# Three-layer compressed interaction network with embedding gathers and a top MLP

A Trainium2 kernel in raw Bass, and a series of changes to it. Each change is traced through the code, then its result is given.

The kernel processes 512 samples in four blocks, each split into four chunks of four tiles, and each tile steps through ten field groups. The gpsimd engine gathers embeddings into `emb` and folds products, the tensor engine does the transposes and matmuls, and the scalar and vector engines share the draining of the PSUM banks. Values are split into a high and a low part to keep precision in the matmuls of the reduced format. The bank `misc` is shared by transposes, `x0t` and the third layer's z matrices, in the order that `USES` lists. Every order between engines comes from counting semaphores, and a small MLP runs after the last block.

## The inputs

The reference program's inputs, by name, type and shape:

~~~text
dense_ctx: float32 [512, 16]
ids: int32 [512, 39]
tbl_0: float32 [125000, 16]
tbl_1: float32 [1000, 16]
tbl_2: float32 [1000, 16]
tbl_3: float32 [1250, 16]
tbl_4: float32 [1250, 16]
tbl_5: float32 [1000, 16]
tbl_6: float32 [125000, 16]
tbl_7: float32 [125000, 16]
tbl_8: float32 [1250, 16]
tbl_9: float32 [1250, 16]
tbl_10: float32 [12500, 16]
tbl_11: float32 [1000, 16]
tbl_12: float32 [12500, 16]
tbl_13: float32 [125000, 16]
tbl_14: float32 [1250, 16]
tbl_15: float32 [1250, 16]
tbl_16: float32 [1000, 16]
tbl_17: float32 [1250, 16]
tbl_18: float32 [125000, 16]
tbl_19: float32 [1000, 16]
tbl_20: float32 [1000, 16]
tbl_21: float32 [1000, 16]
tbl_22: float32 [12500, 16]
tbl_23: float32 [1250, 16]
tbl_24: float32 [1250, 16]
tbl_25: float32 [1250, 16]
tbl_26: float32 [125000, 16]
tbl_27: float32 [1250, 16]
tbl_28: float32 [1000, 16]
tbl_29: float32 [125000, 16]
tbl_30: float32 [125000, 16]
tbl_31: float32 [12500, 16]
tbl_32: float32 [12500, 16]
tbl_33: float32 [1250, 16]
tbl_34: float32 [125000, 16]
tbl_35: float32 [1250, 16]
tbl_36: float32 [1000, 16]
tbl_37: float32 [1000, 16]
tbl_38: float32 [12500, 16]
W_top1: float32 [400, 512]
b_top1: float32 [512]
W_top2: float32 [512, 256]
b_top2: float32 [256]
W_top3: float32 [256, 1]
L0_rec_f0: float32 [1521, 128]
L0_rec_f1: float32 [4992, 128]
L0_rec_f2: float32 [4992, 128]
~~~

## The kernel

This version passes the check below.

~~~python
import numpy as np
import concourse.bass as bass
from concourse import mybir
from contextlib import ExitStack
B, F, D, M = 512, 39, 16, 128
P = 128
BLOCKS = B // P
TB = P // D
CHUNKS = 4
TILES = 4
CPOS = TILES * P
CB = TILES * TB
LO = 64
KX = LO + F
SH = 3
NT = 7
NSHIFT = (F + 1) // 2
PR = SH * F
FG = 4
NG = 10
ZF = TB * F
ZC = ZF + TB
PAD = 2 * TB
H1, H2 = 512, 256
DC = 16
def fields(g):
    return range(FG * g, min(FG * (g + 1), F))
ACT_GROUPS = [g for g in range(NG) if g % 2 == 0]
DVE_GROUPS = [g for g in range(NG) if g % 2 == 1]
NA, ND = len(ACT_GROUPS), len(DVE_GROUPS)
DVE_FIELDS = sum(len(fields(g)) for g in DVE_GROUPS)
FOLDS = NA
SLOTS = TILES * NG
Z_G = 2
COMBINE_G = 8
T_SLOT = {(2, 27): 0, (2, 35): 1, (2, 39): 2, (3, 5): 3}
X0T_SLOT = 9
REP_SLOT = 10
ROLL_SLOT = {11 + 5 * t // 2: t for t in range(NT)}
L0_SLOT = {15 + 5 * t // 2: t for t in range(NT)}
X1_SLOT = 32
EARLY = 11
def slots_back(k, n, back):
    return divmod(k * SLOTS + n - back, SLOTS)
def program(nc, ids, tables, w0a, w0b, w1, w2, wt1, bt1, wt2, bt2, wt3, ctx_t, sel_d, selt_d, ident_d, mask_d, out):
    f32 = mybir.dt.float32
    f32r = mybir.dt.float32r
    i32 = mybir.dt.int32
    ALU = mybir.AluOpType
    ACT = mybir.ActivationFunctionType
    AX = mybir.AxisListType
    stack = ExitStack()
    with stack:
        def sb(name, shape, dt=f32):
            return stack.enter_context(nc.sbuf_tensor(name, shape, dt))
        def pb(name):
            return stack.enter_context(nc.psum_tensor(name, [P, 512], f32))
        def sem(name):
            return stack.enter_context(nc.semaphore(name))
        w1h = sb("w1h", [P, F, M], f32r)
        w1l = sb("w1l", [P, F, M], f32r)
        w2s = sb("w2s", [P, F, M])
        z_all = sb("z_all", [P, F, PAD + B])
        w1raw = z_all[:, :, :].rearrange("p f b -> p (f b)")[:, 0:F * M]
        w0braw = z_all[0:PR, :, :].rearrange("p f b -> p (f b)")[:, F * M:F * M + NT * M]
        selraw = z_all[0:KX, :, :].rearrange("p f b -> p (f b)")[:, 7000:7000 + (NT + 1) * PR]
        seltraw = z_all[0:KX, :, :].rearrange("p f b -> p (f b)")[:, 8000:8000 + F + 1]
        w0s = sb("w0s", [PR, NT, M])
        x1h = sb("x1h", [P, 2, CPOS], f32r)
        x1l = sb("x1l", [P, 2, CPOS], f32r)
        xs = sb("xs", [P, P, D], f32r)
        sel = sb("sel", [KX, NT + 1, PR], f32r)
        selt = sb("selt", [KX, F + 1], f32r)
        ident = sb("ident", [P, P])
        mask = sb("mask", [P, TB])
        bdiag = sb("bdiag", [P, TILES, ZC])
        x0t = sb("x0t", [P, 2, TILES, F + 1])
        cur1 = sb("cur1", [P, TILES, M])
        acc = sb("acc", [P, 2, 2, M])
        fold = sb("fold", [P, 2, FG * M])
        out0 = sb("out0", [P, B])
        out1 = sb("out1", [P, PAD + B])
        idx = sb("idx", [P, F], i32)
        b1c = sb("b1c", [P, H1 // P])
        b2c = sb("b2c", [P, H2 // P])
        w3c = sb("w3c", [P, H2 // P])
        ctx_sb = sb("ctx_sb", [DC, B])
        yrow = sb("yrow", [1, B])
        arena = sb("arena", [P, 22528 // 4])
        prod = arena[:, 0:2560].rearrange("p (s f m) -> p s f m", s=5, f=FG)
        rep = arena[0:PR, 2560:3072]
        z = arena[0:PR, 3072:4608].rearrange("p (s n) -> p s n", s=3)
        emb = arena[:, 4608:4608 + F * D].rearrange("p (f d) -> p f d", d=D)
        wt1_sb = arena[:, 0:2048].rearrange("p (k n) -> p k n", k=4)
        wt2_sb = arena[:, 2048:3072].rearrange("p (k n) -> p k n", k=4)
        h1 = arena[:, 3072:5120].rearrange("p (k n) -> p k n", k=4)
        out2 = arena[:, 5120:5632]
        h2 = fold
        ya = [pb("ya0"), pb("ya1")]
        yd = [pb("yd0"), pb("yd1")]
        roll = [pb("roll0"), pb("roll1")]
        c0 = pb("c0")
        misc = pb("misc")
        first_banks = [ya[0], yd[0], ya[1], yd[1]]
        idx_in = sem("idx_in")
        const_in = sem("const_in")
        w1_in = sem("w1_in")
        late_in = sem("late_in")
        mlp_in = sem("mlp_in")
        emb_in = sem("emb_in")
        out_done = sem("out_done")
        pads_zero = sem("pads_zero")
        startup = sem("startup")
        sel_ready = sem("sel_ready")
        w0_ready = sem("w0_ready")
        w1h_ready = sem("w1h_ready")
        w1l_ready = sem("w1l_ready")
        emb_used = sem("emb_used")
        t_start = sem("t_start")
        misc_full = sem("misc_full")
        misc_free = sem("misc_free")
        xs_hi = sem("xs_hi")
        xs_ready = sem("xs_ready")
        x0t_ready = sem("x0t_ready")
        rep_full = sem("rep_full")
        rep_ready = sem("rep_ready")
        roll_full = sem("roll_full")
        z_ready = sem("z_ready")
        l0_done = sem("l0_done")
        x1_hi = sem("x1_hi")
        x1_ready = sem("x1_ready")
        ya_full = sem("ya_full")
        yd_full = sem("yd_full")
        prod_ready = sem("prod_ready")
        acc_step = sem("acc_step")
        fold_step = sem("fold_step")
        bdiag_ready = sem("bdiag_ready")
        half_step = sem("half_step")
        cur1_ready = sem("cur1_ready")
        z_in = sem("z_in")
        o2_full = sem("o2_full")
        o2_ready = sem("o2_ready")
        h1_full = sem("h1_full")
        h1_ready = sem("h1_ready")
        h2_full = sem("h2_full")
        h2_ready = sem("h2_ready")
        y_full = sem("y_full")
        y_ready = sem("y_ready")
        block = stack.enter_context(nc.Block())
        def uses(last):
            order = []
            for k in range(CHUNKS):
                for n in range(SLOTS):
                    if n % NG == Z_G:
                        order.append(("z", k, n // NG))
                    if (k, n) in T_SLOT and not last:
                        order.append(("t", T_SLOT[k, n]))
                    if n == X0T_SLOT and not (last and k == CHUNKS - 1):
                        order.append(("x0t", k))
            return {what: n for n, what in enumerate(order)}
        USES = {False: uses(False), True: uses(True)}
        def misc_use(bt, last, *what):
            return bt * len(USES[False]) + (5 + USES[last][what])
        FLUSH = misc_use(BLOCKS - 1, True, "z", CHUNKS - 1, TILES - 1) + 1
        @block.sync
        def _(sp):
            sp.dma_start(idx[:], ids[0:P, :]).then_inc(idx_in, 16)
            sp.dma_start(selraw, sel_d).then_inc(const_in, 16)
            sp.dma_start(seltraw, selt_d).then_inc(const_in, 16)
            sp.dma_start(ident[:], ident_d).then_inc(const_in, 16)
            sp.dma_start(mask[:], mask_d).then_inc(const_in, 16)
            sp.dma_start(w0s[:].rearrange("p t m -> p (t m)"), w0a).then_inc(const_in, 16)
            sp.dma_start(w0braw, w0b).then_inc(const_in, 16)
            sp.dma_start(w1raw.rearrange("p (f m) -> p f m", m=M), w1.rearrange("(f g) m -> g f m", g=M)).then_inc(w1_in, 16)
            sp.dma_start(w2s[:], w2.rearrange("(f g) m -> g f m", g=M)).then_inc(late_in, 16)
            sp.dma_start(b1c[:], bt1).then_inc(late_in, 16)
            sp.dma_start(b2c[:], bt2).then_inc(late_in, 16)
            sp.dma_start(w3c[:], wt3).then_inc(late_in, 16)
            sp.dma_start(ctx_sb[:], ctx_t).then_inc(late_in, 16)
            with sp.Fori(0, BLOCKS - 1) as bt:
                sp.wait_ge(emb_in, bt * (16 * F) + 16 * F)
                sp.dma_start(idx[:], ids[bass.ds(bt * P + P, P), :]).then_inc(idx_in, 16)
            sp.wait_ge(cur1_ready, BLOCKS * 16 + 2)
            sp.wait_ge(x1_ready, BLOCKS * CHUNKS)
            sp.dma_start(wt1_sb[:, 0:3, :], wt1[0:3 * P, :].rearrange("(k p) n -> p k n", p=P)).then_inc(mlp_in, 16)
            sp.dma_start(wt1_sb[0:DC, 3, :], wt1[3 * P:3 * P + DC, :]).then_inc(mlp_in, 16)
            sp.dma_start(wt2_sb, wt2.rearrange("(k p) n -> p k n", p=P)).then_inc(mlp_in, 16)
            sp.wait_ge(y_ready, 1)
            sp.dma_start(out.rearrange("b o -> o b"), yrow[:]).then_inc(out_done, 16)
            sp.wait_ge(out_done, 16)
        @block.gpsimd
        def _(pool):
            def gather(f):
                nc.gpsimd.indirect_dma_start(emb[:, f, :], None, tables[f],
                                             bass.IndirectOffsetOnAxis(ap=idx[:, f:f + 1], axis=0)).then_inc(emb_in, 16)
            nc.gpsimd.memset(xs[32:LO, :, :].bitcast(f32), 0.0).then_inc(pads_zero, 1)
            pool.wait_ge(idx_in, 16)
            for f in range(F):
                gather(f)
            pool.wait_ge(idx_in, 32)
            pool.wait_ge(emb_used, 1)
            for f in range(EARLY):
                gather(f)
            def tile_sum(tau, q, extra):
                s = q % 2
                total = fold[:, s, :]
                base = (tau + 1) * FOLDS
                def group(j):
                    return prod[:, j, :, :].rearrange("p f m -> p (f m)")
                pool.wait_ge(prod_ready, tau * NA + 4)
                pool.wait_ge(cur1_ready, tau + 1)
                nc.gpsimd.tensor_tensor(total, group(0), group(1), ALU.add).then_inc(fold_step, 1)
                extra()
                for j in range(2, NA):
                    pool.wait_ge(prod_ready, tau * NA + j + 3)
                    pool.wait_ge(fold_step, base + j - 1)
                    nc.gpsimd.tensor_tensor(total, total, group(j), ALU.add).then_inc(fold_step, 1)
                    extra()
                pool.wait_ge(fold_step, base + NA - 1)
                nc.gpsimd.tensor_tensor(fold[:, s, 0:2 * M], fold[:, s, 0:2 * M], fold[:, s, 2 * M:4 * M],
                                        ALU.add).then_inc(fold_step, 1)
            def block_body(bt, following):
                rest = list(range(EARLY, F)) if following > 0 else []
                early = list(range(EARLY)) if following > 1 else []
                for t in range(CHUNKS * TILES):
                    if t == 13 and early:
                        pool.wait_ge(idx_in, bt * 16 + 48)
                        pool.wait_ge(emb_used, bt + 2)
                        rest = early
                    def extra():
                        if rest:
                            gather(rest.pop(0))
                    tile_sum(bt * 16 + t, t % TILES, extra)
            with pool.Fori(0, BLOCKS - 2) as bt:
                block_body(bt, 2)
            block_body(BLOCKS - 2, 1)
            block_body(BLOCKS - 1, 0)
        @block.scalar
        def _(act):
            act.sem_inc(misc_free, 1)
            act.sem_inc(prod_ready, 2)
            act.wait_ge(const_in, 16 * 6)
            nc.scalar.activation(sel[:].rearrange("p t r -> p (t r)"), selraw, ACT.Copy).then_inc(sel_ready, 1)
            nc.scalar.activation(selt[:], seltraw, ACT.Copy).then_inc(sel_ready, 1)
            act.wait_ge(w1_in, 16)
            nc.scalar.activation(w1h[:].rearrange("p f m -> p (f m)"), w1raw, ACT.Copy).then_inc(w1h_ready, 1)
            def t_hi(use, j, bank=misc):
                act.wait_ge(misc_full, use + 1)
                act.wait_ge(pads_zero, 1)
                nc.scalar.activation(xs[0:F, :, 4 * j:4 * j + 4], bank[0:F, :].rearrange("p (d b) -> p b d", d=4), ACT.Copy)\
                    .then_inc(xs_hi, 1)
            def x0t_out(c, par, use, first=False):
                act.wait_ge(misc_full, use + 1)
                if not first:
                    act.wait_ge(acc_step, c * (TILES * DVE_FIELDS) + (1 - TILES) * DVE_FIELDS)
                nc.scalar.activation(x0t[:, par, :, :].rearrange("p q f -> p (q f)"), misc[:, 0:TILES * (F + 1)],
                                     ACT.Copy).then_inc(x0t_ready, 1)
                act.wait_ge(x0t_ready, c + 1)
                act.sem_inc(misc_free, 1)
            def rep_out(c):
                act.wait_ge(rep_full, c + 1)
                act.wait_ge(z_ready, c * NT)
                nc.scalar.activation(rep, roll[0][0:PR, :], ACT.Copy).then_inc(rep_ready, 1)
            def x1_hi_out(c, par):
                act.wait_ge(l0_done, c * NT + NT)
                nc.scalar.activation(x1h[:, par, :], c0[:], ACT.Copy).then_inc(x1_hi, 1)
            def z_out(col, use, cnt):
                act.wait_ge(misc_full, use + 1)
                nc.scalar.activation(z_all[:, :, bass.ds(col, TB)].rearrange("p f b -> p b f"),
                                     misc[:, 0:ZF].rearrange("p (b f) -> p b f", f=F), ACT.Copy).then_inc(z_in, 1)
                nc.scalar.activation(out1[:, bass.ds(col, TB)], misc[:, ZF:ZC], ACT.Copy).then_inc(z_in, 1)
                act.wait_ge(z_in, cnt)
                act.sem_inc(misc_free, 1)
            def products(tau, k, q, j):
                g = ACT_GROUPS[j]
                n = tau * NA + j
                bank = ya[(q * NA + j) % 2]
                act.wait_ge(ya_full, n + 1)
                act.wait_ge(fold_step, tau * FOLDS + max(j, 1))
                for i, f in enumerate(fields(g)):
                    last = nc.scalar.activation(prod[:, j, i, :], bank[:, i * M:(i + 1) * M], ACT.Copy,
                                                scale=x0t[:, k % 2, q, f:f + 1])
                last.then_inc(prod_ready, 1)
            for j in range(4):
                t_hi(j, j, first_banks[j])
            x0t_out(0, 0, 4, first=True)
            rep_out(0)
            x1_hi_out(0, 0)
            def block_body(bt, last):
                for k in range(CHUNKS):
                    ahead = not (last and k == CHUNKS - 1)
                    c = bt * CHUNKS + k
                    par = (k + 1) % 2
                    for n in range(SLOTS):
                        q, g = divmod(n, NG)
                        tau = bt * 16 + (k * TILES + q)
                        if g == Z_G + 1:
                            z_out(bt * P + (k * TILES + q) * TB, misc_use(bt, last, "z", k, q), tau * 2 + 2)
                        if not last and slots_back(k, n, 1) in T_SLOT:
                            j = T_SLOT[slots_back(k, n, 1)]
                            t_hi(misc_use(bt, last, "t", j), j)
                        if ahead and n == X0T_SLOT + 1:
                            x0t_out(c + 1, par, misc_use(bt, last, "x0t", k))
                        if ahead and n == REP_SLOT + 1:
                            rep_out(c + 1)
                        if ahead and n == X1_SLOT:
                            x1_hi_out(c + 1, par)
                        if g in ACT_GROUPS:
                            products(tau, k, q, ACT_GROUPS.index(g))
            with act.Fori(0, BLOCKS - 1) as bt:
                block_body(bt, False)
            block_body(BLOCKS - 1, True)
            for i in range(2):
                z_out(B + i * TB, FLUSH + i, 2 * (BLOCKS * 16 + 1 + i))
            act.wait_ge(late_in, 16 * 5)
            for i in range(H1 // P):
                act.wait_ge(h1_full, i + 1)
                nc.scalar.activation(h1[:, i, :], [ya[0], yd[0], ya[1], yd[1]][i][:], ACT.Relu, bias=b1c[:, i:i + 1])\
                    .then_inc(h1_ready, 1)
            for i in range(H2 // P):
                act.wait_ge(h2_full, i + 1)
                nc.scalar.activation(h2[:, i, :], roll[i][:], ACT.Relu, bias=b2c[:, i:i + 1]).then_inc(h2_ready, 1)
        @block.vector
        def _(dve):
            nc.vector.memset(cur1[:, 2:4, :], 0.0).then_inc(startup, 1)
            nc.vector.memset(acc[:, 1, :, :], 0.0).then_inc(startup, 1)
            nc.vector.memset(fold[:, 1, 0:2 * M], 0.0).then_inc(startup, 1)
            nc.vector.memset(bdiag[:, 2:4, :], 0.0).then_inc(startup, 1)
            dve.wait_ge(startup, 4)
            dve.sem_inc(cur1_ready, 1)
            dve.sem_inc(fold_step, FOLDS)
            dve.sem_inc(acc_step, DVE_FIELDS)
            dve.sem_inc(bdiag_ready, 2)
            dve.wait_ge(const_in, 16 * 6)
            for q in range(TILES):
                nc.vector.tensor_copy(bdiag[:, q, ZF:ZC], mask[:]).then_inc(startup, 1)
            nc.vector.tensor_tensor(w0s[:].rearrange("p t m -> p (t m)"), w0s[:].rearrange("p t m -> p (t m)"), w0braw,
                                    ALU.add).then_inc(w0_ready, 1)
            dve.wait_ge(w1h_ready, 1)
            nc.vector.tensor_tensor(w1l[:].rearrange("p f m -> p (f m)"), w1raw,
                                    w1h[:].rearrange("p f m -> p (f m)").bitcast(f32), ALU.subtract).then_inc(w1l_ready, 1)
            def t_lo(n, j, bank=misc):
                dve.wait_ge(xs_hi, n)
                nc.vector.tensor_tensor(xs[LO:KX, :, 4 * j:4 * j + 4], bank[0:F, :].rearrange("p (d b) -> p b d", d=4),
                                        xs[0:F, :, 4 * j:4 * j + 4].bitcast(f32), ALU.subtract).then_inc(xs_ready, 1)
                dve.wait_ge(xs_ready, n)
                dve.sem_inc(misc_free, 1)
            def pair_products(c, t):
                dve.wait_ge(rep_ready, c + 1)
                dve.wait_ge(roll_full, c * NT + t + 1)
                if t >= 3:
                    dve.wait_ge(l0_done, c * NT + t - 2)
                nc.vector.tensor_tensor(z[:, t % 3, :], roll[(t + 1) % 2][0:PR, :], rep, ALU.mult).then_inc(z_ready, 1)
            def x1_lo_out(c, par, sample):
                dve.wait_ge(x1_hi, c + 1)
                nc.vector.tensor_tensor(x1l[:, par, :], c0[:], x1h[:, par, :].bitcast(f32), ALU.subtract)
                nc.vector.tensor_reduce(out0[:, bass.ds(sample, CB)], c0[:].rearrange("p (b d) -> p b d", d=D),
                                        AX.X, ALU.add).then_inc(x1_ready, 1)
            def combine(tau, q):
                dve.wait_ge(fold_step, (tau + 2) * FOLDS)
                dve.wait_ge(acc_step, (tau + 2) * DVE_FIELDS)
                both = acc[:, q % 2, :, :]
                nc.vector.tensor_tensor(both.rearrange("p c m -> p (c m)"), both.rearrange("p c m -> p (c m)"),
                                        fold[:, q % 2, 0:2 * M], ALU.add).then_inc(half_step, 1)
                dve.wait_ge(half_step, tau + 2)
                nc.vector.tensor_tensor(cur1[:, q, :], both[:, 0, :], both[:, 1, :], ALU.add).then_inc(cur1_ready, 1)
            def make_bdiag(c, tau, k, q):
                dve.wait_ge(x0t_ready, c + 1)
                xt = x0t[:, k % 2, q, 0:F].unsqueeze(1).broadcast_to([P, TB, F])
                mk = mask[:].unsqueeze(2).broadcast_to([P, TB, F])
                nc.vector.tensor_tensor(bdiag[:, q, 0:ZF].rearrange("p (b f) -> p b f", f=F), xt, mk, ALU.mult)\
                    .then_inc(bdiag_ready, 1)
            def accumulate(tau, k, q, j):
                g = DVE_GROUPS[j]
                n = tau * ND + j
                bank = yd[(q * ND + j) % 2]
                step = (tau + 1) * DVE_FIELDS + (fields(g)[0] - FG * (j + 1))
                dve.wait_ge(yd_full, n + 1)
                for i, f in enumerate(fields(g)):
                    s = x0t[:, k % 2, q, f:f + 1]
                    y = bank[:, i * M:(i + 1) * M]
                    a = acc[:, q % 2, i % 2, :]
                    if j == 0 and i < 2:
                        last = nc.vector.tensor_scalar(a, y, s, None, ALU.mult)
                    else:
                        dve.wait_ge(acc_step, step + i - 1)
                        last = nc.vector.scalar_tensor_tensor(out=a, in0=y, scalar=s, in1=a, op0=ALU.mult, op1=ALU.add)
                    last.then_inc(acc_step, 1)
            for j in range(4):
                t_lo(j + 1, j, first_banks[j])
            for t in range(NT):
                pair_products(0, t)
            x1_lo_out(0, 0, 0)
            def block_body(bt, last):
                for k in range(CHUNKS):
                    ahead = not (last and k == CHUNKS - 1)
                    c = bt * CHUNKS + k
                    for n in range(SLOTS):
                        q, g = divmod(n, NG)
                        tau = bt * 16 + (k * TILES + q)
                        if g == 0:
                            dve.wait_ge(z_in, tau * 2)
                            make_bdiag(c, tau, k, q)
                        if g == COMBINE_G:
                            combine(tau - 1, (q - 1) % TILES)
                        if not last and slots_back(k, n, 2) in T_SLOT:
                            j = T_SLOT[slots_back(k, n, 2)]
                            t_lo(bt * 4 + 4 + j + 1, j)
                        if ahead and n - 2 in ROLL_SLOT:
                            pair_products(c + 1, ROLL_SLOT[n - 2])
                        if ahead and n == X1_SLOT + 1:
                            x1_lo_out(c + 1, (k + 1) % 2, bt * P + (k + 1) * CB)
                        if g in DVE_GROUPS:
                            accumulate(tau, k, q, DVE_GROUPS.index(g))
            with dve.Fori(0, BLOCKS - 1) as bt:
                block_body(bt, False)
            block_body(BLOCKS - 1, True)
            combine(BLOCKS * 16 - 1, 3)
            dve.wait_ge(o2_full, 1)
            nc.vector.tensor_copy(out2, c0[:]).then_inc(o2_ready, 1)
            dve.wait_ge(y_full, 1)
            nc.vector.tensor_copy(yrow[:], misc[0:1, :]).then_inc(y_ready, 1)
        @block.tensor
        def _(pe):
            mm = nc.tensor.matmul
            def transpose_embeddings(j, bank):
                for i in range(4):
                    d = 4 * j + i
                    last = nc.tensor.transpose(bank[0:F, i * P:(i + 1) * P], emb[:, :, d], ident[:])
                last.then_inc(misc_full, 1)
            def x0t_mm(bt1, k, use):
                pe.wait_ge(xs_ready, bt1 * 4 + 4)
                pe.wait_ge(misc_free, use + 1)
                xv = xs[0:KX, :, :].rearrange("p b d -> p (b d)")
                for q in range(TILES):
                    last = mm(misc[:, q * (F + 1):(q + 1) * (F + 1)], xv[:, k * CPOS + q * P:k * CPOS + (q + 1) * P],
                              selt[:], start=True, stop=True)
                last.then_inc(misc_full, 1)
            def select_mm(bank, s, k):
                xv = xs[0:KX, :, :].rearrange("p b d -> p (b d)")
                return mm(bank[0:PR, :], sel[:, s, :], xv[:, k * CPOS:(k + 1) * CPOS], start=True, stop=True)
            def rep_mm(c, k):
                pe.wait_ge(z_ready, c * NT)
                select_mm(roll[0], NT, k).then_inc(rep_full, 1)
            def roll_mm(c, t, k):
                if t == 1:
                    pe.wait_ge(rep_ready, c + 1)
                if t >= 2:
                    pe.wait_ge(z_ready, c * NT + t - 1)
                select_mm(roll[(t + 1) % 2], t, k).then_inc(roll_full, 1)
            def l0_mm(c, t):
                if t == 0:
                    pe.wait_ge(x1_ready, c)
                pe.wait_ge(z_ready, c * NT + t + 1)
                mm(c0[:], w0s[:, t, :], z[:, t % 3, :], start=(t == 0), stop=(t == NT - 1)).then_inc(l0_done, 1)
            def l1_mm(tau, k, q, g):
                f0, nf = fields(g)[0], len(fields(g))
                par = k % 2
                hi = x1h[:, par, q * P:(q + 1) * P]
                lo = x1l[:, par, q * P:(q + 1) * P]
                wh = w1h[:, f0:f0 + nf, :].rearrange("p f m -> p (f m)")
                wl = w1l[:, f0:f0 + nf, :].rearrange("p f m -> p (f m)")
                if g in ACT_GROUPS:
                    j = ACT_GROUPS.index(g)
                    bank, full, n = ya[(q * NA + j) % 2], ya_full, tau * NA + j
                    pe.wait_ge(prod_ready, n + 1)
                else:
                    j = DVE_GROUPS.index(g)
                    bank, full, n = yd[(q * ND + j) % 2], yd_full, tau * ND + j
                    done = sum(len(fields(x)) for x in DVE_GROUPS[:j - 1]) if j else -len(fields(DVE_GROUPS[-1]))
                    pe.wait_ge(acc_step, (tau + 1) * DVE_FIELDS + done)
                o = bank[:, 0:nf * M]
                mm(o, hi, wh, start=True, stop=False)
                mm(o, hi, wl, start=False, stop=False)
                mm(o, lo, wh, start=False, stop=True).then_inc(full, 1)
            def z_mm(slot, q, use):
                pe.wait_ge(misc_free, use + 1)
                pe.wait_ge(bdiag_ready, slot + 1)
                pe.wait_ge(cur1_ready, slot + 1)
                mm(misc[:, 0:ZC], cur1[:, q, :], bdiag[:, q, :], start=True, stop=True).then_inc(misc_full, 1)
            pe.wait_ge(const_in, 16 * 6)
            pe.wait_ge(pads_zero, 1)
            pe.wait_ge(emb_in, 16 * F)
            for j in range(4):
                transpose_embeddings(j, first_banks[j])
            pe.wait_ge(misc_full, 4)
            pe.sem_inc(emb_used, 1)
            pe.wait_ge(sel_ready, 2)
            x0t_mm(0, 0, 4)
            rep_mm(0, 0)
            pe.wait_ge(w0_ready, 1)
            roll_mm(0, 0, 0)
            roll_mm(0, 1, 0)
            for t in range(NT):
                l0_mm(0, t)
                if t + 2 < NT:
                    roll_mm(0, t + 2, 0)
            pe.wait_ge(w1h_ready, 1)
            pe.wait_ge(w1l_ready, 1)
            pe.wait_ge(startup, 8)
            def block_body(bt, last):
                for k in range(CHUNKS):
                    ahead = not (last and k == CHUNKS - 1)
                    c = bt * CHUNKS + k
                    nk = (k + 1) % CHUNKS
                    nbt = bt + 1 if k == CHUNKS - 1 else bt
                    pe.wait_ge(x1_ready, c + 1)
                    for n in range(SLOTS):
                        q, g = divmod(n, NG)
                        tau = bt * 16 + (k * TILES + q)
                        if g == Z_G:
                            z_mm(tau, (q - 2) % TILES, misc_use(bt, last, "z", k, q))
                        if not last and (k, n) in T_SLOT:
                            j = T_SLOT[k, n]
                            if j == 0:
                                pe.wait_ge(emb_in, bt * (16 * F) + 32 * F)
                            pe.wait_ge(misc_free, misc_use(bt, last, "t", j) + 1)
                            pe.sem_inc(t_start, 1)
                            transpose_embeddings(j, misc)
                            if j == 3:
                                pe.wait_ge(misc_full, misc_use(bt, last, "t", j) + 1)
                                pe.sem_inc(emb_used, 1)
                        if ahead and n == X0T_SLOT:
                            x0t_mm(nbt, nk, misc_use(bt, last, "x0t", k))
                        if ahead and n == REP_SLOT:
                            rep_mm(c + 1, nk)
                        if ahead and n in ROLL_SLOT:
                            roll_mm(c + 1, ROLL_SLOT[n], nk)
                        if ahead and n in L0_SLOT:
                            l0_mm(c + 1, L0_SLOT[n])
                        l1_mm(tau, k, q, g)
            with pe.Fori(0, BLOCKS - 1) as bt:
                block_body(bt, False)
            block_body(BLOCKS - 1, True)
            for i in range(2):
                z_mm(BLOCKS * 16 + i, 2 + i, FLUSH + i)
            pe.wait_ge(late_in, 16 * 5)
            pe.wait_ge(z_in, 2 * (BLOCKS * 16 + 2))
            for f in range(F):
                last = mm(c0[:], w2s[:, f, :], z_all[:, f, PAD:], start=(f == 0), stop=(f == F - 1))
            last.then_inc(o2_full, 1)
            pe.wait_ge(mlp_in, 16 * 3)
            pe.wait_ge(acc_step, (BLOCKS * 16 + 1) * DVE_FIELDS)
            pe.wait_ge(prod_ready, BLOCKS * 16 * NA + 2)
            banks = [ya[0], yd[0], ya[1], yd[1]]
            for i in range(H1 // P):
                cols = slice(i * P, (i + 1) * P)
                mm(banks[i][:], wt1_sb[:, 0, cols], out0[:], start=True, stop=False)
                mm(banks[i][:], wt1_sb[:, 1, cols], out1[:, PAD:], start=False, stop=False)
                mm(banks[i][:], wt1_sb[0:DC, 3, cols], ctx_sb[:], start=False, stop=False)
            pe.wait_ge(o2_ready, 1)
            for i in range(H1 // P):
                cols = slice(i * P, (i + 1) * P)
                mm(banks[i][:], wt1_sb[:, 2, cols], out2, start=False, stop=True).then_inc(h1_full, 1)
            for kk in range(H1 // P):
                pe.wait_ge(h1_ready, kk + 1)
                for i in range(H2 // P):
                    last = mm(roll[i][:], wt2_sb[:, kk, i * P:(i + 1) * P], h1[:, kk, :], start=(kk == 0),
                              stop=(kk == H1 // P - 1))
                    if kk == H1 // P - 1:
                        last.then_inc(h2_full, 1)
            for kk in range(H2 // P):
                pe.wait_ge(h2_ready, kk + 1)
                last = mm(misc[0:1, :], w3c[:, kk:kk + 1], h2[:, kk, :], start=(kk == 0), stop=(kk == H2 // P - 1))
            last.then_inc(y_full, 1)
def pair_rows():
    f = np.arange(F)
    return [(f * F + (f + s) % F, ((f + s) % F) * F + f) for s in range(NSHIFT)]
def selections():
    s = np.zeros((KX, NT + 1, PR), np.float32)
    for t in range(NT + 1):
        for j in range(SH):
            shift = 0 if t == NT else SH * t + j
            if shift >= NSHIFT:
                continue
            for f in range(F):
                g = (f + shift) % F
                s[g, t, j * F + f] = s[LO + g, t, j * F + f] = 1.0
    return s
def kernel(**inputs):
    import concourse.bacc as _bacc
    from concourse.bass_utils import run_bass_kernel_spmd as _run
    a = {k: np.ascontiguousarray(v) for k, v in inputs.items()}
    w0 = a["L0_rec_f0"]
    w0a = np.zeros((PR, NT, M), w0.dtype)
    w0b = np.zeros((PR, NT, M), w0.dtype)
    for s, (ra, rb) in enumerate(pair_rows()):
        t, j = divmod(s, SH)
        w0a[j * F:(j + 1) * F, t] = w0[ra]
        if s:
            w0b[j * F:(j + 1) * F, t] = w0[rb]
    selt = np.zeros((KX, F + 1), np.float32)
    selt[np.arange(F), np.arange(F)] = selt[LO + np.arange(F), np.arange(F)] = 1.0
    mask = (np.arange(P)[:, None] // D == np.arange(TB)[None, :]).astype(np.float32)
    arrays = {"ids": a["ids"]}
    for f in range(F):
        arrays[f"tbl_{f}"] = a[f"tbl_{f}"]
    arrays.update(
        w0a=w0a.reshape(PR, NT * M), w0b=w0b.reshape(PR, NT * M), w1=a["L0_rec_f1"], w2=a["L0_rec_f2"],
        wt1=a["W_top1"], bt1=np.ascontiguousarray(a["b_top1"].reshape(-1, P).T),
        wt2=a["W_top2"], bt2=np.ascontiguousarray(a["b_top2"].reshape(-1, P).T),
        wt3=np.ascontiguousarray(a["W_top3"].reshape(-1, P).T), ctx_t=np.ascontiguousarray(a["dense_ctx"].T),
        sel=selections().reshape(KX, (NT + 1) * PR), selt=selt, ident=np.eye(P, dtype=np.float32), mask=mask)
    nc = _bacc.Bacc("TRN2", target_bir_lowering=False, num_devices=1)
    d = {k: nc.dram_tensor(f"in_{k}", v.shape, mybir.dt.from_np(v.dtype), kind="ExternalInput").ap()
         for k, v in arrays.items()}
    out = nc.dram_tensor("out_y", (B, 1), mybir.dt.float32, kind="ExternalOutput").ap()
    program(nc, d["ids"], [d[f"tbl_{f}"] for f in range(F)], d["w0a"], d["w0b"], d["w1"], d["w2"], d["wt1"], d["bt1"],
            d["wt2"], d["bt2"], d["wt3"], d["ctx_t"], d["sel"], d["selt"], d["ident"], d["mask"], out)
    r = _run(nc, [{f"in_{k}": v for k, v in arrays.items()}], core_ids=[0])
    return r.results[0]["out_y"]
~~~

## The check

Each version is built for the chip and then run in the instruction-level simulator with its race detector on. The run must end, and the outputs must be finite and agree with the reference within bounds. A version can fail by a data race (a PSUM bank conflict among them), a semaphore race, a deadlock, NaN or inf, wrong values, a read of memory that it has not written, or a refusal by the build. The simulator fills memory that was never written with NaN and refuses most reads of bytes that still belong to an earlier tile.

## Change 1, to the kernel above

~~~diff
--- before.py
+++ after.py
@@ -31,15 +31,15 @@
 DVE_FIELDS = sum(len(fields(g)) for g in DVE_GROUPS)
 FOLDS = NA
 SLOTS = TILES * NG
-Z_G = 2
-COMBINE_G = 8
-T_SLOT = {(2, 27): 0, (2, 35): 1, (2, 39): 2, (3, 5): 3}
+Z_G = 3
+COMBINE_G = 9
+T_SLOT = {(2, 27): 0, (2, 36): 1, (2, 39): 2, (3, 6): 3}
 X0T_SLOT = 9
 REP_SLOT = 10
 ROLL_SLOT = {11 + 5 * t // 2: t for t in range(NT)}
 L0_SLOT = {15 + 5 * t // 2: t for t in range(NT)}
 X1_SLOT = 32
-EARLY = 11
+EARLY = 9
 def slots_back(k, n, back):
     return divmod(k * SLOTS + n - back, SLOTS)
 def program(nc, ids, tables, w0a, w0b, w1, w2, wt1, bt1, wt2, bt2, wt3, ctx_t, sel_d, selt_d, ident_d, mask_d, out):
@@ -210,12 +210,11 @@
                 pool.wait_ge(prod_ready, tau * NA + 4)
                 pool.wait_ge(cur1_ready, tau + 1)
                 nc.gpsimd.tensor_tensor(total, group(0), group(1), ALU.add).then_inc(fold_step, 1)
-                extra()
                 for j in range(2, NA):
+                    extra()
                     pool.wait_ge(prod_ready, tau * NA + j + 3)
                     pool.wait_ge(fold_step, base + j - 1)
                     nc.gpsimd.tensor_tensor(total, total, group(j), ALU.add).then_inc(fold_step, 1)
-                    extra()
                 pool.wait_ge(fold_step, base + NA - 1)
                 nc.gpsimd.tensor_tensor(fold[:, s, 0:2 * M], fold[:, s, 0:2 * M], fold[:, s, 2 * M:4 * M],
                                         ALU.add).then_inc(fold_step, 1)
@@ -401,8 +400,6 @@
                         if g == 0:
                             dve.wait_ge(z_in, tau * 2)
                             make_bdiag(c, tau, k, q)
-                        if g == COMBINE_G:
-                            combine(tau - 1, (q - 1) % TILES)
                         if not last and slots_back(k, n, 2) in T_SLOT:
                             j = T_SLOT[slots_back(k, n, 2)]
                             t_lo(bt * 4 + 4 + j + 1, j)
@@ -410,6 +407,8 @@
                             pair_products(c + 1, ROLL_SLOT[n - 2])
                         if ahead and n == X1_SLOT + 1:
                             x1_lo_out(c + 1, (k + 1) % 2, bt * P + (k + 1) * CB)
+                        if g == COMBINE_G:
+                            combine(tau - 1, (q - 1) % TILES)
                         if g in DVE_GROUPS:
                             accumulate(tau, k, q, DVE_GROUPS.index(g))
             with dve.Fori(0, BLOCKS - 1) as bt:
~~~

The change shifts Z_G, COMBINE_G and two T_SLOT entries by one slot, lowers EARLY to 9, moves extra() ahead of each later fold, and places combine after x1_lo_out. Two things are to be checked: whether all engines still use and free misc in the order USES gives without a circular wait, and whether the extra() calls per tile issue every gather in rest and early.

`uses` lists z at slots 3, 13, 23, 33, x0t at 9, and t at (2, 27), (2, 36), (2, 39), (3, 6); the tensor program tests the same constants in the same order. The scalar program takes each use one slot later, and `t_lo` runs two slots later. The tightest gaps are (2, 36) to (2, 39), freed by `t_lo` at (2, 38), and (3, 6) to (3, 9), freed at (3, 8). The tensor work that each freeing call needs is all issued before the next use. `z_mm` in tile tau needs `cur1_ready` at tau + 1, which the `combine` at group 9 of tile tau - 1 supplies from the folds of tile tau - 2. No wait points forward.

`extra()` now runs before folds j = 2, 3, 4, three calls a tile. `rest` holds 39 - 9 = 30 gathers, used up by the third call of tile 9, while the `emb_in` wait stands in tile 10, group 7. From `t == 13` three tiles give nine calls, exactly the nine fields of `early`. Its `emb_used` wait is met from (3, 6), in tile 12.

Verdict: it passes the check.

Result: the version passed the check.

## Change 2, on top of change 1

~~~diff
--- before.py
+++ after.py
@@ -386,7 +386,7 @@
                         last = nc.vector.scalar_tensor_tensor(out=a, in0=y, scalar=s, in1=a, op0=ALU.mult, op1=ALU.add)
                     last.then_inc(acc_step, 1)
             for j in range(4):
-                t_lo(j + 1, j, first_banks[j])
+                t_lo(j + 1, j)
             for t in range(NT):
                 pair_products(0, t)
             x1_lo_out(0, 0, 0)
@@ -400,9 +400,10 @@
                         if g == 0:
                             dve.wait_ge(z_in, tau * 2)
                             make_bdiag(c, tau, k, q)
-                        if not last and slots_back(k, n, 2) in T_SLOT:
-                            j = T_SLOT[slots_back(k, n, 2)]
-                            t_lo(bt * 4 + 4 + j + 1, j)
+                        if g == 8:
+                            combine(tau - 1, (q - 1) % TILES)
+                        if ahead and k == CHUNKS - 1 and n - 1 in T_SLOT:
+                            t_lo(bt * 4 + 4 + T_SLOT[n - 1] + 1, T_SLOT[n - 1])
                         if ahead and n - 2 in ROLL_SLOT:
                             pair_products(c + 1, ROLL_SLOT[n - 2])
                         if ahead and n == X1_SLOT + 1:
~~~

The change makes the startup t_lo calls use their default bank, rewrites the loop's t_lo condition and argument, and adds a combine call at g == 8. Two things are to be checked: whether the bank each startup t_lo reads holds the embeddings transposed for that j, and whether the new condition on T_SLOT runs t_lo once for every t_hi in the loop.

The startup transposes call `transpose_embeddings(j, first_banks[j])`, which writes `ya[0]`, `yd[0]`, `ya[1]`, `yd[1]`, and `t_hi(j, j, first_banks[j])` reads those banks. `t_lo` has the default `bank=misc`, so `t_lo(j + 1, j)` reads `misc[0:F, :]`. The first writer of `misc` is `x0t_mm(0, 0, 4)`, which waits for `xs_ready` at 4, and only the four startup `t_lo` calls raise it to 4. The call for j = 0 is released by the first `xs_hi` increment and therefore reads `misc` before anything has written it. On a chip the low rows of `xs` would be whatever the bank held minus the high part.

The keys of `T_SLOT` are pairs such as (2, 27), while `n - 1 in T_SLOT` looks up an integer, so it is false in all 40 slots. The loop would run no `t_lo` for its four `t_hi` calls per pass, and `misc_free` would miss four increments. The added `combine` at `g == 8` also doubles the one at `COMBINE_G`. Both faults lie in `block_body`, which the vector program enters only after the startup reads of `misc`.

Verdict: it reads memory that it has not written, or goes out of bounds.

Result: the version read memory that it had not written, or went out of bounds.

~~~text
RuntimeError: Attempt to read data for psum tensor misc (id: 8) accessed memory that's uninitialized
~~~

## Change 3, on top of change 1

~~~diff
--- before.py
+++ after.py
@@ -210,11 +210,12 @@
                 pool.wait_ge(prod_ready, tau * NA + 4)
                 pool.wait_ge(cur1_ready, tau + 1)
                 nc.gpsimd.tensor_tensor(total, group(0), group(1), ALU.add).then_inc(fold_step, 1)
+                extra()
                 for j in range(2, NA):
-                    extra()
                     pool.wait_ge(prod_ready, tau * NA + j + 3)
                     pool.wait_ge(fold_step, base + j - 1)
                     nc.gpsimd.tensor_tensor(total, total, group(j), ALU.add).then_inc(fold_step, 1)
+                    extra()
                 pool.wait_ge(fold_step, base + NA - 1)
                 nc.gpsimd.tensor_tensor(fold[:, s, 0:2 * M], fold[:, s, 0:2 * M], fold[:, s, 2 * M:4 * M],
                                         ALU.add).then_inc(fold_step, 1)
~~~

The change moves extra() in tile_sum to follow the first add and each later fold, giving four calls per tile in place of three. Two things are to be checked: whether rest is empty before it is replaced by early at t == 13 and early is empty by the block's end, and whether gathers at their new positions write emb only after the emb_used wait that covers them.

With `EARLY` at 9, `rest` holds 30 gathers and each tile makes four calls. Tiles 0 to 6 issue 28 and the second call of tile 7 the last, so `rest` is empty well before `rest = early` at `t == 13`, and before the tensor program's `emb_in` wait in tile 10, group 7. `early` holds nine: tiles 13 and 14 issue eight and the first call of tile 15 the ninth. The second to last block has an empty `early`, and the last block issues none.

The fields of `rest` write `emb` for block bt + 1. They follow `pool.wait_ge(emb_used, 1)` in the first pass, and the `emb_used` wait at `t == 13` of the preceding pass later on. That wait stands before `tile_sum` of tile 13, so moving a call inside `tile_sum` cannot carry a gather across it; the Trainium skill's page "DMA: Bandwidth & Descriptors" says that the issuing sequencer does the waiting before dispatch. The increment comes at (3, 6), after `misc_full` shows the j == 3 transposes done, and needs no fold of tile 13.

Verdict: it passes the check.

Result: the version passed the check.

## Change 4, on top of change 1

~~~diff
--- before.py
+++ after.py
@@ -39,7 +39,7 @@
 ROLL_SLOT = {11 + 5 * t // 2: t for t in range(NT)}
 L0_SLOT = {15 + 5 * t // 2: t for t in range(NT)}
 X1_SLOT = 32
-EARLY = 9
+EARLY = 11
 def slots_back(k, n, back):
     return divmod(k * SLOTS + n - back, SLOTS)
 def program(nc, ids, tables, w0a, w0b, w1, w2, wt1, bt1, wt2, bt2, wt3, ctx_t, sel_d, selt_d, ident_d, mask_d, out):
~~~

The change raises EARLY from 9 to 11, which moves two fields from the rest list to the early list and to the gathers issued ahead of the loop. Two things are to be checked: whether the rest gathers are all issued before transposes depend on the emb_in wait, and whether the extra() calls from t == 13 to the block's end cover every field in early.

`extra()` runs before folds j = 2, 3, 4, three calls a tile. `rest` now holds 28 fields, and the first call of tile 9 issues the last. The `emb_in` wait stands at slot (2, 27), in tile 10, group 7, so `rest` itself is issued in time.

From `t == 13` tiles 13, 14 and 15 make nine calls, but `early` lists 11 fields, so fields 9 and 10 are never gathered there. Block 1 still gets 11 + 28 = 39. Block 2 gets nine in pass bt = 0 and 28 in pass bt = 1, whose `rest` starts at field 11. That makes 39 + 39 + 9 + 28 = 115 gathers, 1840 counts, while the wait at bt = 1 asks for 624 + 1248 = 1872.

The tensor program stops there, ahead of the j = 0 transposes. The scalar program at (2, 28) waits in `t_hi` for their `misc_full`, ahead of group 8's products. The gpsimd program waits in tile 10's j = 4 fold for that `prod_ready`, and its next gathers lie behind it at `t == 13`. The three wait on each other for good.

Verdict: it deadlocks.

Result: the version deadlocked.

~~~text
DeadlockException: Deadlock detected!
simulate(): machine quiescent with 5 timeline(s) still parked — deadlock:
  Core 0: PE waits for PL, PL waits for ACT, ACT waits for PE.
  The program has branches, so an instruction said to be still to come may never run.
  Core 0: PE is stuck at I-6997 (RegisterAlu, just before kernel.py:428): emb_in (Sem105) is 1840 and must be >= 1872. PL I-268 (DMACopy, kernel.py:194) adds 16 on each pass of its loop, and PL is stuck in that loop at I-690; 64 more instructions would add to it.
  Core 0: PL is stuck at I-690 (RegisterAlu, just before kernel.py:217): prod_ready (Sem129) is 136 and must be >= 137. ACT I-1470 (Activation, kernel.py:280) adds 1 on each pass of its loop, and ACT is stuck in that loop at I-2215; 159 more instructions would add to it.
[cut]
~~~
